# A change to a kernel

A Trainium2 kernel in raw Bass. Each change is traced through the code before it is run; then its result is given, and at the end why.

## The inputs

From the reference program:

~~~python
kernel_name = 'mk_xattn_ffn_d4_seqx_r4_557b29'
~~~

The reference program's inputs, by name, type and shape:

~~~text
x: float32 [4, 512, 256]
ctx_1024: float32 [4, 512, 256]
mask_BxSxS2_ff0: float32 [4, 512, 512]
L0_xattn_Wq: float32 [256, 256]
L0_xattn_Wk: float32 [256, 256]
L0_xattn_Wv: float32 [256, 256]
L0_xattn_Wo: float32 [256, 256]
L0_ffn_attention_mask: float32 [4, 1, 1024, 1024]
L0_ffn_position_ids: int32 [4, 1024]
L0_ffn_router_w: float32 [256, 1]
L0_ffn_router_b: float32 [1]
L0_ffn_wq: float32 [256, 256]
L0_ffn_wk: float32 [256, 256]
L0_ffn_wv: float32 [256, 256]
L0_ffn_wo: float32 [256, 256]
L0_ffn_w1: float32 [256, 1024]
L0_ffn_w2: float32 [1024, 256]
L0_ffn_ln1: float32 [256]
L0_ffn_ln2: float32 [256]
L1_ffn_clip_x: float32 [1]
L1_ffn_clip_down: float32 [1]
L1_ffn_w_gate: float32 [704, 256]
L1_ffn_w_up: float32 [704, 256]
L1_ffn_w_down: float32 [256, 704]
L2_xattn_Wq: float32 [256, 256]
L2_xattn_bq: float32 [256]
L2_xattn_Wk: float32 [256, 256]
L2_xattn_bk: float32 [256]
L2_xattn_Wv: float32 [256, 256]
L2_xattn_bv: float32 [256]
L2_xattn_Wo: float32 [256, 256]
L2_xattn_bo: float32 [256]
L2_ffn_w_router: float32 [8, 256]
L2_ffn_w1_stack: float32 [8, 256, 256]
L2_ffn_w2_stack: float32 [8, 256, 256]
L2_ffn_ws1: float32 [512, 256]
L2_ffn_ws2: float32 [256, 512]
L3_xattn_ln_g: float32 [256]
L3_xattn_ln_b: float32 [256]
L3_xattn_cln_g: float32 [256]
L3_xattn_cln_b: float32 [256]
L3_xattn_Wq: float32 [256, 1024]
L3_xattn_Wkv: float32 [256, 128]
L3_xattn_Wout: float32 [1024, 256]
L3_xattn_W1: float32 [256, 2048]
L3_xattn_W2: float32 [1024, 256]
L3_ffn_gate_w: float32 [8, 256]
L3_ffn_w1: float32 [8, 256, 704]
L3_ffn_w2: float32 [8, 704, 256]
L3_ffn_w3: float32 [8, 256, 704]
~~~

## The kernel

This version passes the check below. Parts that the changes do not touch are left out, as marked.

~~~python
from contextlib import ExitStack
import concourse.bass as bass
from concourse import mybir
ALU = mybir.AluOpType
ACT = mybir.ActivationFunctionType
AX = mybir.AxisListType.X
F32 = mybir.dt.float32
F16 = mybir.dt.float16
BF16 = mybir.dt.bfloat16
I32 = mybir.dt.int32
P = 128
B = 4
S = 512
D = 256
TT = S // P
# ... lines 16 to 18 left out
class Stage:
    def __init__(self, core, name):
        self.core, self.nc, self.name, self.ctx = core, core.nc, name, ExitStack()
        self.sems = []
    def __enter__(self):
        return self
    def __exit__(self, *exc):
        done = self.ctx.__exit__(*exc)
# ... lines 27 to 29 left out
    def sb(self, name, shape, dt=F32):
        return self.ctx.enter_context(self.nc.sbuf_tensor(f"{self.name}_{name}", shape, dt))
    def sem(self, name):
        self.sems.append(self.nc.alloc_semaphore(f"{self.name}_{name}"))
        return self.sems[-1]
    def block(self):
        return self.ctx.enter_context(self.nc.Block())
class Chain:
    def __init__(self, eng, sem, base=0):
        self.eng, self.sem, self.base, self.n = eng, sem, base, 0
# ... lines 40 to 43 left out
class Steps:
    def __init__(self, sem, names):
        assert len(set(names)) == len(names)
        self.sem, self.names, self.next = sem, names, 0
# ... lines 48 to 50 left out
        ins.then_inc(self.sem, 1)
    def wait(self, eng, name, it=0):
# ... lines 53 to 64 stand in the diff
        for part in self.parts(dve, it, src, dst, done):
            part()
    def parts(self, dve, it, src, dst, done):
        link = Chain(dve, self.stats, it * self.LINKS)
# ... lines 69 to 100 stand in the diff
    with Stage(core, "load") as st:
        loaded, zeroed, made = st.sem("x_loaded"), st.sem("ident_zeroed"), st.sem("ident_made")
# ... lines 103 to 108 left out
        def _(pool):
            nc.gpsimd.memset(core.neg_half[:], -0.5)
# ... lines 111 to 116 left out
        last = nc.tensor.transpose(core.ps[:, bank, j * P:(j + 1) * P], src[:, j, c * P:(c + 1) * P], core.ident[:])
    last.then_inc(inc, 1)
def sigmoid_attention_stage(core):
    nc, dram = core.nc, core.dram
    HG = 4
# ... lines 122 to 127 left out
    with Stage(core, "l0x") as st:
        norm = Norm(st)
        raw = {n: st.sb(f"{n}_raw", [P, DC, cols]) for n, cols in (("wk", HG * P), ("wv", D), ("wq", HG * P))}
# ... lines 131 to 133 left out
        xn = st.sb("xn", [P, TT, D])
# ... lines 135 to 138 left out
        oT = st.sb("oT", [P, HG, S])
# ... lines 140 to 143 left out
        xn_ready, ring_full, ring_free = st.sem("xn_ready"), st.sem("ring_full"), st.sem("ring_free")
# ... lines 145 to 162 left out
        def _(pool):
            with pool.Fori(0, B) as b:
                norm.pool(pool, b)
        @block.tensor
        def _(pe):
            pe.sem_inc(probs_used, SLOTS)
            pe.wait_ge(weights_in, 80)
            pe.wait_ge(weights_split, 3)
            with pe.Fori(0, B) as b:
# ... lines 172 to 180 left out
                def three(cols, lhsT, l_cols, rhs, r_cols):
# ... lines 182 to 194 left out
                pe.wait_ge(xn_ready, b + 1)
# ... lines 196 to 236 left out
        def _(act):
            act.sem_inc(probs_ready, SLOTS)
# ... lines 239 to 268 left out
        def _(dve):
            V = nc.vector
            dve.sem_inc(ring_free, 2)
            dve.sem_inc(p_lo_ready, SLOTS)
            dve.sem_inc(c_lo, 1)
# ... lines 274 to 277 left out
            def ahead(b):
# ... lines 279 to 281 left out
                return [context, *norm.parts(dve, b, lambda j: core.x[:, b * TT + j, :], lambda j: xn[:, j, :], xn_ready)]
            def batch(b, following):
# ... lines 284 to 307 left out
                def rows(g):
                    ring[0] += 1
                    dve.wait_ge(probs_used, b * UNITS + SLOTS + (g + 1) * UNITS // HG)
                    V.tensor_copy(oT[:, g, :], core.ps[:, ring_bank(ring[0] - 1), :]).then_inc(ring_free, 1)
# ... lines 312 to 334 left out
def mixture_of_depths_stage(core):
    nc, dram = core.nc, core.dram
    K = S // 8
    HALF = 64
    T2 = 2
    H, HD = 16, 16
    HG, STRIP = 4, 32
    F = 1024
# ... lines 343 to 349 stand in the diff
        pos = st.sb("pos", [P, B * TT], I32)
        wcol = st.sb("wcol", [P, TT, B])
        wrow, work, chosen, above, ones = (st.sb(n, [B, S]) for n in ("wrow", "work", "chosen", "above", "ones"))
        top = st.sb("top", [B, K])
        last8 = st.sb("last8", [B, 8])
        base = st.sb("slot_base", [B, 1])
        slot, keep = st.sb("slot", [P, B, TT]), st.sb("keep", [P, B, TT])
# ... lines 357 to 363 stand in the diff
        xs = st.sb("xs", [P, T2, NA])
        ss, rms = st.sb("ss", [P, T2]), st.sb("rms", [P, T2])
        hn = st.sb("hn", [P, T2, D])
        hT = st.sb("hT", [P, DC, T2 * P])
# ... lines 368 to 376 left out
        qT, kT = (st.sb(n, [P, HG, T2 * P]) for n in ("qT", "kT"))
        prob = st.sb("prob", [P, H, P])
        probT = st.sb("probT", [P, H, P])
        mx, total, inv = (st.sb(n, [P, H]) for n in ("mx", "total", "inv"))
        o = st.sb("o", [P, T2, D])
        oT = st.sb("oT", [P, DC, T2 * P])
        x1 = st.sb("x1", [P, T2, D])
# ... lines 384 to 390 stand in the diff
        act_s = Steps(st.sem("act_steps"), ["sincos", "exp0", "exp1"] + [f"gelu{f}" for f in range(FT)])
        PE = (["w_rows", "slot_cols"] + [f"pickT{t}" for t in range(4)] + ["gather", "bias", "hT", "q", "k", "v", "qT", "kT"]
              + sum([[f"scores{t}", *[f"probT{t}{r}" for r in range(4)], f"av{t}"] for t in range(T2)], [])
# ... lines 394 to 403 stand in the diff
            sp.dma_start(rw[:], dram["l0f_rw"].to_broadcast([P, D])).then_inc(small_in, 16)
            sp.dma_start(rb[:], dram["l0f_rb"].to_broadcast([P, 1])).then_inc(small_in, 16)
            sp.dma_start(freq[:], dram["rope_freq"].to_broadcast([P, HD // 2])).then_inc(small_in, 16)
            sp.dma_start(pos[:], dram["pos"]).then_inc(small_in, 16)
            sp.dma_start(base[:], dram["slot_base"]).then_inc(small_in, 16)
            sp.dma_start(ln1[:], dram["l0f_ln1"]).then_inc(small_in, 16)
# ... lines 410 to 426 stand in the diff
        @block.scalar
        def _(act):
            ve_s.wait(act, "angles")
            nc.scalar.activation(sin[:], ang[:], ACT.Sin)
            act_s.done(nc.scalar.activation(cos[:], ang[:], ACT.Sin, scale=0.5), "sincos")
            for t in range(T2):
                ve_s.wait(act, f"biased{t}")
# ... lines 434 to 436 left out
                act_s.done(nc.scalar.activation(gT[:, f, :], core.ps[:, f % 4, 0:T2 * P], ACT.Gelu_apprx_tanh), f"gelu{f}")
        @block.tensor
# ... lines 439 to 445 stand in the diff
            pe_s.done(last, "w_rows")
            ve_s.wait(pe, "slots")
# ... lines 448 to 452 left out
            ve_s.wait(pe, "pick")
            for b in range(B):
                for j in range(TT):
                    last = nc.tensor.transpose(ps[:, 2 + b, j * P:(j + 1) * P], pick[:, b * TT + j, :], ident[:])
                pe_s.done(last, f"pickT{b}")
            for t in range(T2):
                for n in range(2 * TT):
# ... lines 460 to 475 stand in the diff
                                            pick[:, t * 2 * TT + n, :], start=(n == 0), stop=(n == 2 * TT - 1))
            pe_s.done(last, "bias")
            ve_s.wait(pe, "hn")
# ... lines 479 to 484 left out
            turn(hn, 2, "hT")
            ve_s.wait(pe, "hT")
            pe.wait_ge(weights_in, 16 * 6)
            for bank, w, name in ((3, wq, "q"), (4, wk, "k"), (5, wv, "v")):
                for t in range(T2):
                    for c in range(DC):
                        last = nc.tensor.matmul(ps[:, bank, t * D:(t + 1) * D], hT[:, c, t * P:(t + 1) * P], w[:, c, :],
                                                start=(c == 0), stop=(c == DC - 1))
                pe_s.done(last, name)
            for src, bank, name in ((q, 6, "q"), (k, 0, "k")):
                ve_s.wait(pe, name)
                if name == "k":
                    ve_s.wait(pe, "bias")
                    pe.wait_ge(half_free, B + 1)
# ... lines 499 to 504 left out
            for t in range(T2):
                ve_s.wait(pe, "kT")
                if t:
                    ve_s.wait(pe, "o0")
                for r in range(4):
                    for g in range(HG):
                        last = nc.tensor.matmul(ps[:, 2 + r, g * P:(g + 1) * P],
                                                qT[r * STRIP:(r + 1) * STRIP, g, t * P:(t + 1) * P],
                                                kT[r * STRIP:(r + 1) * STRIP, g, t * P:(t + 1) * P], start=True, stop=True,
                                                tile_position=(r * STRIP, 0))
                pe_s.done(last, f"scores{t}")
                ve_s.wait(pe, f"probs{t}")
                for r in range(4):
                    for n in range(4):
                        last = nc.tensor.transpose(ps[:, 2 + r, n * P:(n + 1) * P], prob[:, r * 4 + n, :], ident[:])
                    pe_s.done(last, f"probT{t}{r}")
                ve_s.wait(pe, f"probT{t}3")
                for h in range(H):
                    n = (h % HG) * 4 + h // HG
                    last = nc.tensor.matmul(ps[:, 6, h * HD:(h + 1) * HD], probT[:, n, :], v[:, t, h * HD:(h + 1) * HD],
# ... lines 525 to 527 left out
            turn(o, 7, "oT")
            ve_s.wait(pe, "oT")
            for t in range(T2):
                for c in range(DC):
                    last = nc.tensor.matmul(ps[:, 0, t * D:(t + 1) * D], oT[:, c, t * P:(t + 1) * P], wo[:, c, :],
                                            start=(c == 0), stop=(c == DC - 1))
            pe_s.done(last, "proj")
            ve_s.wait(pe, "h2")
            turn(hn, 1, "h2T")
            ve_s.wait(pe, "h2T")
            for f in range(FT):
                if f >= 4:
                    act_s.wait(pe, f"gelu{f - 4}")
                for c in range(DC):
                    last = nc.tensor.matmul(ps[:, f % 4, 0:T2 * P], w1[:, c, f * P:(f + 1) * P], hT[:, c, :],
# ... lines 543 to 551 left out
            for t in range(B * TT):
                if t >= 4:
                    ve_s.wait(pe, f"row{t - 4}")
                pe_s.done(nc.tensor.matmul(ps[:, t % 4, 0:D], pickT[:, t, :], y[:, t // (2 * TT), :], start=True, stop=True),
                          f"scatter{t}")
        @block.vector
        def _(dve):
            ps = core.ps
            V = nc.vector
            dve.sem_inc(half_free, 1)
            V.memset(bar[0:HALF, 0:HALF - 1], 0.0)
            V.memset(bar[0:HALF, HALF - 1:P], NEG)
            V.memset(bar[HALF:P, 0:HALF], NEG)
# ... lines 565 to 573 stand in the diff
                last.then_inc(weighed, 1)
                dve.wait_ge(weighed, b + 1)
            link = Chain(dve, order)
            link(V.tensor_copy(xa[:, :, D + 1], pos[:]))
            link(V.tensor_scalar(xa[:, :, D], xa[:, :, D], rb[:, 0:1], None, ALU.add))
            ve_s.done(V.tensor_copy(wcol[:].rearrange("p j b -> p b j"), xa[:, :, D].rearrange("p (b j) -> p b j", b=B)),
                      "wcol")
            pe_s.wait(dve, "w_rows")
            link(V.tensor_copy(wrow[:], ps[0:B, 0, :]))
            ve_s.done(V.tensor_copy(work[:], ps[0:B, 0, :]), "wrow")
            ve_s.wait(dve, "wrow")
# ... lines 585 to 592 left out
            link(V.tensor_tensor(chosen[:], work[:], wrow[:], ALU.not_equal))
            link(V.tensor_scalar(above[:], wrow[:], top[:, K - 1:K], None, ALU.is_gt))
# ... lines 595 to 598 left out
            ve_s.done(V.tensor_scalar(work[:], work[:], -1.0, None, ALU.add), "slots")
            pe_s.wait(dve, "slot_cols")
            V.tensor_copy(slot[:].rearrange("p b j -> p j b"), ps[:, 1, 0:16].rearrange("p (j b) -> p j b", b=B))
            ve_s.done(V.tensor_scalar(keep[:].rearrange("p b j -> p j b"), ps[:, 1, 16:32].rearrange("p (j b) -> p j b", b=B),
                                      -1.0, 1.0, ALU.mult, ALU.add), "cols")
            ve_s.wait(dve, "cols")
            for t in range(B * TT):
                last = V.tensor_scalar(pick[:, t, :], iota[:], slot[:, t // TT, t % TT:t % TT + 1], None, ALU.is_equal)
            ve_s.done(last, "pick")
            for b in range(B):
                pe_s.wait(dve, f"pickT{b}")
                ve_s.done(V.tensor_copy(pickT[:, b * TT:(b + 1) * TT, :], ps[:, 2 + b, :]), f"pickT{b}")
            pe_s.wait(dve, "gather")
            ve_s.done(V.tensor_copy(xs[:], ps[:, 6:8, 0:NA]), "xs")
            with dve.Fori(0, B) as b:
                dve.wait_ge(half_full, b + 1)
                V.tensor_copy(half_mask[:, bass.ds(b * TT, TT), :], ps[:, 0, :].rearrange("p (k s) -> p k s", s=P)
                              ).then_inc(half_free, 1)
            pe_s.wait(dve, "bias")
            ve_s.done(V.tensor_tensor(bias[:], ps[:, 1, 0:T2 * P].rearrange("p (t s) -> p t s", s=P),
                                      bar[:].unsqueeze(1).to_broadcast([P, T2, P]), ALU.add), "bias")
            def rms_norm(src, n, name):
# ... lines 621 to 626 left out
                for t in range(T2):
                    last = V.tensor_scalar(hn[:, t, :], src[:, t, 0:D], rms[:, t:t + 1], None, ALU.mult)
                ve_s.done(last, name)
            def gained(bank, gain, name):
                for c in range(DC):
                    last = V.tensor_scalar(hT[:, c, :], ps[:, bank, c * T2 * P:(c + 1) * T2 * P], gain[:, c:c + 1],
                                           None, ALU.mult)
                ve_s.done(last, name)
            ve_s.wait(dve, "xs")
            rms_norm(xs, 1, "hn")
            pe_s.wait(dve, "hT")
            gained(2, ln1, "hT")
            for t in range(T2):
                last = V.tensor_scalar(ang[:, t, 0:8], freq[:], xs[:, t, D + 1:D + 2], None, ALU.mult)
# ... lines 641 to 647 left out
            ve_s.done(V.tensor_copy(ang[:, :, 8:16], ang[:, :, 0:8]), "angles")
# ... lines 649 to 674 left out
            for t in range(T2):
# ... lines 676 to 690 left out
                for r in range(4):
                    pe_s.wait(dve, f"probT{t}{r}")
# ... lines 693 to 696 left out
            pe_s.wait(dve, "oT")
            ve_s.done(V.tensor_copy(oT[:], ps[:, 7, :].rearrange("p (c s) -> p c s", c=DC)), "oT")
            pe_s.wait(dve, "proj")
            ve_s.done(V.tensor_tensor(x1[:], xs[:, :, 0:D], ps[:, 0, :].rearrange("p (t d) -> p t d", t=T2), ALU.add), "x1")
            ve_s.wait(dve, "x1")
            rms_norm(x1, 2, "h2")
            pe_s.wait(dve, "h2T")
# ... lines 704 to 714 left out
def causal_attention_stage(core):
    nc, dram = core.nc, core.dram
    SCALE = D ** -0.5
    with Stage(core, "l1x") as st:
        norm = Norm(st)
        xn = st.sb("xn", [P, TT, D])
        xnT = st.sb("xnT", [P, DC, S])
        ctx = st.sb("ctx", [P, 2, TT, D])
# ... lines 723 to 725 left out
        probT = st.sb("probT", [P, 2, S])
        top, shift, total, inv = (st.sb(n, [P, TT]) for n in ("top", "shift", "total", "inv"))
        ctx_in = [st.sem(f"ctx_in{i}") for i in range(2)]
        xn_ready, zeroed, future_made = st.sem("xn_ready"), st.sem("zeroed"), st.sem("future_made")
# ... lines 730 to 732 left out
        ve_s = Steps(st.sem("vector_steps"), ["xT"] + sum([[f"masked{q}", f"max{q}", f"shift{q}"] for q in range(TT)], [])
# ... lines 734 to 737 left out
        def _(sp):
            with sp.Fori(0, B // 2) as pair:
                for i in range(2):
                    sp.wait_ge(row_used, pair * 2 + i + 1)
                    sp.dma_start(ctx[:, i, :, :], dram["ctx"][pair * 2 + i].rearrange("(j p) d -> p j d", p=P)).then_inc(ctx_in[i], 16)
                    sp.dma_start(ctxT[:, i, :, :], dram["ctxT"][pair * 2 + i].rearrange("(c p) s -> p c s", p=P)).then_inc(ctx_in[i], 16)
        @block.gpsimd
        def _(pool):
# ... lines 746 to 749 left out
            with pool.Fori(0, B) as b:
                norm.pool(pool, b)
        @block.tensor
        def _(pe):
            ps = core.ps
            pe.sem_inc(row_used, 2)
            with pe.Fori(0, B // 2) as pair:
                for i in range(2):
                    b = pair * 2 + i
                    pe.wait_ge(xn_ready, b + 1)
                    for c in range(DC):
                        for j in range(TT):
                            last = nc.tensor.transpose(ps[:, 6 + c, j * P:(j + 1) * P], xn[:, j, c * P:(c + 1) * P], core.ident[:])
# ... lines 763 to 770 left out
                    for q in range(TT):
                        act_s.wait(pe, f"exp{q}", b)
                        if q >= 2:
                            ve_s.wait(pe, f"probT{q - 2}", b)
# ... lines 775 to 778 left out
                        ve_s.wait(pe, f"probT{q}", b)
                        if q >= 2:
                            ve_s.wait(pe, f"row{q - 2}", b)
                        for k in range(q + 1):
                            last = nc.tensor.matmul(ps[:, 6 + q % 2, 0:D], probT[:, q % 2, k * P:(k + 1) * P],
                                                    ctx[:, i, k, :], start=(k == 0), stop=(k == q))
                        pe_s.done(last, f"out{q}")
                    ve_s.wait(pe, f"row{TT - 1}", b)
                    pe.sem_inc(row_used, 1)
        @block.scalar
        def _(act):
            with act.Fori(0, B) as b:
                for q in range(TT):
                    ve_s.wait(act, f"shift{q}", b)
                    act_s.done(nc.scalar.activation(prob[:, q, 0:(q + 1) * P], core.ps[:, q, 0:(q + 1) * P], ACT.Exp,
                                                    bias=shift[:, q:q + 1], scale=SCALE, accum_out=total[:, q:q + 1]),
                               f"exp{q}")
        @block.vector
        def _(dve):
            ps, V = core.ps, nc.vector
            dve.wait_ge(future_made, 1)
            def tokens(b):
                return norm.parts(dve, b, lambda j: core.x[:, b * TT + j, :], lambda j: xn[:, j, :], xn_ready)
            def batch(b, following):
                pe_s.wait(dve, "xT", b)
                ve_s.done(V.tensor_copy(xnT[:], ps[:, 6:8, :]), "xT")
                for q in range(TT):
# ... lines 806 to 809 left out
                    ve_s.done(V.tensor_reduce(top[:, q:q + 1], ps[:, q, 0:(q + 1) * P], AX, ALU.max), f"max{q}")
                    ve_s.wait(dve, f"max{q}", b)
                    ve_s.done(V.tensor_scalar(shift[:, q:q + 1], top[:, q:q + 1], -SCALE, None, ALU.mult), f"shift{q}")
                for q in range(TT):
# ... lines 814 to 816 left out
                    ve_s.done(V.tensor_copy(probT[:, q % 2, 0:(q + 1) * P], ps[:, 4 + q % 2, 0:(q + 1) * P]), f"probT{q}")
# ... lines 818 to 821 left out
                    row = core.x[:, b * TT + q, :]
                    ve_s.done(V.scalar_tensor_tensor(out=row, in0=ps[:, 6 + q % 2, 0:D], scalar=inv[:, q:q + 1], in1=row,
                                                     op0=ALU.mult, op1=ALU.add), f"row{q}")
# ... lines 825 to 829 left out
def quantised_ffn_stage(core):
    nc, dram = core.nc, core.dram
    F = 704
    FT = -(-F // P)
    rows = [min(P, F - f * P) for f in range(FT)]
# ... lines 835 to 841 stand in the diff
        silu = st.sb("silu", [P, SLOTS, S])
        xr = st.sb("xr", [P, TT, D])
# ... lines 844 to 859 left out
        xmax, hmax = st.sb("xmax", [P, B * TT]), st.sb("hmax", [P, B])
# ... lines 861 to 863 left out
        xn_ready, max_ready, order = st.sem("xn_ready"), st.sem("max_ready"), st.sem("vector_order")
# ... lines 865 to 884 left out
                sp.dma_start(clip[:, i:i + 1], dram[n].to_broadcast([P, 1])).then_inc(small_in, 16)
        @block.gpsimd
# ... lines 887 to 894 stand in the diff
                                               ).then_inc(pool_max, 1)
        @block.scalar
# ... lines 897 to 949 left out
        @block.vector
        def _(dve):
# ... lines 952 to 962 stand in the diff
                link(V.tensor_scalar(tmp, tmp, -QMAX - 1.0, ROUND, ALU.max, ALU.add))
                return V.tensor_scalar(dst, tmp, ROUND, None, ALU.subtract)
            def global_scale(i, maxima):
                link(V.tensor_reduce(own[:, i:i + 1], maxima, AX, ALU.max))
                V.tensor_copy(own[:, i:i + 1], own[:, i:i + 1]).then_inc(own_ready, 1)
                dve.wait_ge(pool_max, i + 1)
# ... lines 969 to 975 stand in the diff
            for n in ("gate", "up", "down"):
                full = DC if n == "down" else FT - 1
                if n != "down":
                    V.memset(wmax[n][:, full:FT], 1.0)
                link(V.tensor_reduce(wmax[n][:, 0:full], wraw[n][:, 0:full, :], AX, ALU.max, apply_absolute_value=True))
                if n != "down":
                    link(V.tensor_reduce(wmax[n][0:rows[-1], full:FT], wraw[n][0:rows[-1], full:FT, :], AX, ALU.max,
                                         apply_absolute_value=True))
                link(V.tensor_scalar(wmax[n][:], wmax[n][:], 1.0 / QMAX, None, ALU.mult))
                link(V.reciprocal(winv[n][:], wmax[n][:]))
                tiles = [(c, P) for c in range(DC)] if n == "down" else list(enumerate(rows))
                for f, m in tiles:
# ... lines 988 to 990 left out
                for f, m in tiles:
# ... lines 992 to 994 left out
                for f, m in tiles:
# ... lines 996 to 1016 left out
            V.memset(hT[rows[-1]:P, FT - 1, :], 0.0)
            with dve.Fori(0, B) as b:
                chain = Chain(dve, ve_x, b * 2)
                levels(chain, xq[:], xn[:, bass.ds(b * TT, TT), :], inv[:, 0:1], xr[:]).then_inc(xq_ready, 1)
                dve.wait_ge(xT_full, b + 1)
                V.tensor_copy(xqT[:], ps[:, 6, :].bitcast(BF16).rearrange("p (c s) -> p c s", c=DC)).then_inc(xT_ready, 1)
                for f, m in enumerate(rows):
                    dve.wait_ge(silu_ready, b * FT + f + 1)
                    V.scalar_tensor_tensor(out=hT[0:m, f, bass.ds(b * S, S)], in0=ps[0:m, 2 * (f % SLOTS) + 1, :],
                                           scalar=up_scale[0:m, f:f + 1], in1=silu[0:m, f % SLOTS, :],
                                           op0=ALU.mult, op1=ALU.mult).then_inc(hidden_ready, 1)
# ... lines 1028 to 1034 stand in the diff
                chain = Chain(dve, ve_h, b * 2)
                levels(chain, hq[:], hT[:, :, bass.ds(b * S, S)], inv[:, 1:2], hr[:]).then_inc(hq_ready, 1)
                for j in range(TT):
# ... lines 1038 to 1040 left out
                    row = core.x[:, b * TT + j, :]
                    last = V.tensor_tensor(row, row, part[:, j, :], ALU.add)
                last.then_inc(ve_r, 1)
                dve.wait_ge(ve_r, b + 1)
def autocorrelation_stage(core):
    nc, dram = core.nc, core.dram
    BEST = 12
    with Stage(core, "l2x") as st:
        norm = Norm(st)
        xn = st.sb("xn", [P, TT, D])
# ... lines 1051 to 1068 left out
        xn_ready, order, rows_out, circulant_in = (st.sem(n) for n in ("xn_ready", "order", "rows_out", "circulant_in"))
# ... lines 1070 to 1083 left out
        def _(sp):
# ... lines 1085 to 1096 left out
            for b in range(B):
                for j in range(TT):
                    src = bass.AP(tensor=rows.tensor, offset=b * 2 * S + S - j * P - (P - 1), ap=[[1, P], [1, S]])
# ... lines 1100 to 1104 left out
        def _(pool):
            with pool.Fori(0, B) as b:
                norm.pool(pool, b)
        @block.scalar
        def _(act):
# ... lines 1110 to 1114 left out
            nc.scalar.activation(gain[:], mean[:], ACT.Exp, bias=shift[:, 0:1]).then_inc(exp_done, 1)
        @block.tensor
        def _(pe):
            ps = core.ps
            pe.sem_inc(ctx_used, 1)
            pe.wait_ge(weights_in, 16 * 6)
            with pe.Fori(0, B) as b:
                pe.wait_ge(xn_ready, b + 1)
# ... lines 1123 to 1138 left out
                pe.sem_inc(ctx_used, 1)
# ... lines 1140 to 1150 left out
            with pe.Fori(0, B) as b:
# ... lines 1152 to 1160 left out
                pe.sem_inc(ctx_used, 1)
# ... lines 1162 to 1227 left out
class Router:
    def __init__(self, st, name, keep_turned):
        self.st, self.nc, self.core, self.w_name, self.keep_turned = st, st.nc, st.core, name, keep_turned
        self.norm = Norm(st)
        self.xn = st.sb("xn", [P, TT, D])
        self.xnT = st.sb("xnT", [P, DC, S])
        if keep_turned:
            self.xT = st.sb("xT", [P, B, DC, S])
        self.kept_rows = st.sb("kept_rows", [P, B * TT, D])
        self.w = st.sb("w_router", [P, DC, 8])
        self.logits = st.sb("logits", [P, B * TT, 8])
        self.probs = st.sb("probs", [P, B * TT, 16])
        self.marked = st.sb("marked", [P, B * TT, 16])
        self.best = st.sb("best", [P, B * TT, 8])
        self.chosen = st.sb("chosen", [P, B * TT, 8])
        self.top, self.total, self.inv = (st.sb(n, [P, B * TT]) for n in ("top", "total", "inv"))
        self.w_in, self.xn_ready, self.order = st.sem("router_in"), st.sem("xn_ready"), st.sem("router_order")
        self.pe = Steps(st.sem("pe_router_steps"), ["xT", "logits"])
        self.ve = Steps(st.sem("vector_router_steps"), ["xT", "logits"])
        self.kept = st.sem("kept")
        self.centred, self.exp_done = st.sem("centred"), st.sem("exp_done")
    def sync(self, sp):
        sp.dma_start(self.w[:], self.core.dram[self.w_name].rearrange("(c p) n -> p c n", p=P)).then_inc(self.w_in, 16)
    def pool(self, pool):
        with pool.Fori(0, B) as b:
            self.norm.pool(pool, b)
    def tensor(self, pe):
        nc, ps = self.nc, self.core.ps
        pe.wait_ge(self.w_in, 16)
        with pe.Fori(0, B) as b:
            pe.wait_ge(self.xn_ready, b + 1)
# ... lines 1259 to 1269 left out
    def scalar(self, act):
        nc = self.nc
        with act.Fori(0, B) as b:
            act.wait_ge(self.xn_ready, b + 1)
# ... lines 1274 to 1280 left out
    def vector(self, dve):
        V, ps = self.nc.vector, self.core.ps
        def norm(b):
            self.norm.vector(dve, b, lambda j: self.core.x[:, b * TT + j, :], lambda j: self.xn[:, j, :], self.xn_ready)
        def batch(b, last):
            self.pe.wait(dve, "xT", b)
            dve.wait_ge(self.xn_ready, b + 1)
            self.ve.done(V.tensor_copy(self.xnT[:], ps[:, 0:2, :]), "xT")
            dve.wait_ge(self.kept, b + 1)
            if not last:
                norm(b + 1)
            self.pe.wait(dve, "logits", b)
            self.ve.done(V.tensor_copy(self.logits[:, bass.ds(b * TT, TT), :],
                                       ps[:, 2, 0:TT * 8].rearrange("p (j e) -> p j e", e=8)), "logits")
        norm(0)
        with dve.Fori(0, B - 1) as b:
            batch(b, last=False)
        batch(B - 1, last=True)
        self.ve.wait(dve, "logits", B - 1)
        link = Chain(dve, self.order)
        shape = [P, B * TT, 8]
        link(V.tensor_reduce(self.top[:], self.logits[:], AX, ALU.max))
        V.tensor_tensor(self.logits[:], self.logits[:], self.top[:].unsqueeze(2).to_broadcast(shape), ALU.subtract
                        ).then_inc(self.centred, 1)
        dve.wait_ge(self.exp_done, 1)
        link(V.tensor_reduce(self.total[:], self.logits[:], AX, ALU.add))
        link(V.reciprocal(self.inv[:], self.total[:]))
        link(V.memset(self.probs[:, :, 8:16], -1.0))
        link(V.tensor_tensor(self.probs[:, :, 0:8], self.logits[:], self.inv[:].unsqueeze(2).to_broadcast(shape), ALU.mult))
        for t in range(B * TT):
            last = V.max(self.best[:, t, :], self.probs[:, t, :])
        link(last)
        link(V.tensor_tensor(self.total[:], self.best[:, :, 0], self.best[:, :, 1], ALU.add))
        link(V.memset(self.best[:, :, 2:8], -1.0))
        for t in range(B * TT):
            last = V.match_replace(self.marked[:, t, :], self.best[:, t, :], self.probs[:, t, :], 2.0)
        link(last)
        link(V.tensor_tensor(self.chosen[:], self.marked[:, :, 0:8], self.probs[:, :, 0:8], ALU.not_equal))
        return link
class Slots:
# ... lines 1321 to 1324 left out
    W = D + 2
    LOOPED = (K - 2) // 2
    def __init__(self, st, router, scaled):
        T, E, K, W, N = self.T, self.E, self.K, self.W, self.N
        U32 = mybir.dt.uint32
        self.nc, self.core, self.router, self.scaled, self.dram = st.nc, st.core, router, scaled, st.core.dram
        self.earlier, self.ones = st.sb("earlier", [P, P]), st.sb("ones", [P, P])
        self.numbers = st.sb("numbers", [P, T, 2])
        self.starts = st.sb("starts", [P, E])
        self.block_no = st.sb("block_no", [P, K])
        self.spare_no = st.sb("spare_no", [P, 2 * K])
        self.blank = st.sb("blank", [P, 2 * K, W])
        self.y_in = self.blank[:, 0:2 * T, 0:D].rearrange("p (c t) d -> p c t d", c=2)
        self.slot, self.is_second = (st.sb(n, [P, T, E]) for n in ("slot", "is_second"))
        self.sums = st.sb("sums", [P, 2, T, E])
        self.filled = st.sb("filled", [P, E, E])
        self.blocks, self.ends, self.counts = st.sb("blocks", [P, E]), st.sb("ends", [P, 2, E]), st.sb("counts", [P, E])
        self.ended = st.sb("ended", [P, K, E])
        self.expert, self.expert_no = st.sb("expert", [P, K]), st.sb("expert_no", [P, K], I32)
        self.slots, self.slot_no = st.sb("slots", [P, T, 2]), st.sb("slot_no", [P, T, 2], U32)
        self.slot_sum = st.sb("slot_sum", [P, T])
        self.weight = st.sb("weight", [P, T, 2])
        self.out_rows = st.sb("out_rows", [P, T, 2, W])
        self.xs = st.sb("xs", [P, 2, 2, W])
        if not scaled:
            self.xT = st.sb("xT_block", [P, 2, DC, N])
        self.y = st.sb("y", [P, 2, 2, D])
        self.numbers_of, self.weight_of = st.sb("numbers_of", [P, K, 2]), st.sb("weight_of", [P, K, 2])
        self.row_no = st.sb("row_no", [P, 2, 2], U32)
        self.const_in, self.cleared, self.blank_ready = st.sem("const_in"), st.sem("cleared"), st.sem("blank_ready")
        self.placed, self.ranks_full, self.experts_known = st.sem("placed"), st.sem("ranks_full"), st.sem("experts_known")
        self.rows_ready, self.scattered = st.sem("rows_ready"), st.sem("scattered")
        self.xs_in = [st.sem(f"xs_in{i}") for i in range(2)]
        self.turned, self.xT_ready = st.sem("turned"), st.sem("xT_ready")
        self.y_ready, self.row_no_ready = st.sem("y_ready"), st.sem("row_no_ready")
        self.y_out = [st.sem(f"y_out{i}") for i in range(2)]
        self.y_back = [st.sem(f"y_back{b}") for b in range(B)]
        self.added = st.sem("added")
    def sync_constants(self, sp):
        dram = self.dram
# ... lines 1365 to 1442 left out
        nc, ps, TE = self.nc, self.core.ps, self.T * self.E
# ... lines 1444 to 1494 left out
        V, ps, T, E, K, N = self.nc.vector, self.core.ps, self.T, self.E, self.K, self.N
        sums, ends, counts, blocks, slot, slots, is_second = (
            self.sums, self.ends, self.counts, self.blocks, self.slot, self.slots, self.is_second)
# ... lines 1498 to 1544 left out
    def vector_take(self, dve, r, i, tokens):
        V, k, xs, W = self.nc.vector, r * 2 + i, self.xs, self.W
# ... lines 1547 to 1572 left out
def relu_experts_stage(core):
    nc, dram = core.nc, core.dram
    FT = 2
    UNITS = 2 * B
    with Stage(core, "l2f") as st:
        router = Router(st, "l2f_router", keep_turned=True)
        slots = Slots(st, router, scaled=False)
# ... lines 1580 to 1582 left out
        relu, hT = st.sb("relu_shared", [P, 2, FT, S]), st.sb("hT_shared", [P, 2, FT, S])
# ... lines 1584 to 1613 left out
        def _(pe):
            ps = core.ps
            pe.sem_inc(down_full, 2)
# ... lines 1617 to 1668 left out
        def _(act):
            act.sem_inc(slots.y_ready, 2)
            act.sem_inc(relu_ready, 2)
# ... lines 1672 to 1696 left out
        def _(dve):
            ps, V = core.ps, nc.vector
            dve.sem_inc(hidden_ready, 2)
# ... lines 1700 to 1735 left out
def gated_experts_stage(core, out):
    nc, dram = core.nc, core.dram
# ... lines 1738 to 1742 left out
    with Stage(core, "l3f") as st:
        router = Router(st, "l3f_router", keep_turned=False)
        slots = Slots(st, router, scaled=True)
# ... lines 1746 to 1782 left out
        def _(pe):
            ps = core.ps
            pe.sem_inc(down_full, 2)
# ... lines 1786 to 1815 left out
        def _(act):
            ps = core.ps
            act.sem_inc(slots.y_ready, 2)
# ... lines 1819 to 1845 left out
        def _(dve):
            ps, V = core.ps, nc.vector
            dve.sem_inc(hidden_ready, RING)
            dve.sem_inc(h_lo_ready, RING)
# ... lines 1850 to 1880 left out
class WeightSplit:
# ... lines 1882 to 1885 left out
    def __init__(self, st):
        self.nc, self.dram = st.nc, st.core.dram
        self.raw, self.parts = st.sb("raw", [P, 2, self.M]), st.sb("raw_parts", [P, 2, 2, self.M], F16)
        self.raw_in = [st.sem(f"raw_in{i}") for i in range(2)]
        self.parts_out = [st.sem(f"parts_out{i}") for i in range(2)]
        self.order = st.sem("split_order")
# ... lines 1892 to 1917 left out
def parallel_attention_stage(core):
    nc, dram = core.nc, core.dram
    H, HD = 16, 64
# ... lines 1921 to 1926 left out
    with Stage(core, "l3x") as st:
# ... lines 1928 to 1933 left out
        xn = st.sb("xn", [P, TT, D])
# ... lines 1935 to 1937 left out
        ctx, mask = st.sb("ctx", [P, TT, D]), st.sb("mask", [P, TT, S])
# ... lines 1939 to 1944 left out
        biased = st.sb("biased", [P, 4, S])
        hidden = biased[:, 0:3, :]
        prob, probT = st.sb("prob", [P, 4, S]), st.sb("probT", [P, 4, S])
# ... lines 1948 to 1956 left out
        kv_in, small_in, ctx_in, mask_in = (st.sem(n) for n in ("kv_in", "small_in", "ctx_in", "mask_in"))
        batch_done, ctx_used = st.sem("batch_done"), st.sem("ctx_used")
        xn_ready, xn2_ready, cn_ready = st.sem("xn_ready"), st.sem("xn2_ready"), st.sem("cn_ready")
# ... lines 1960 to 1966 left out
        def _(sp):
            def context(b):
                sp.dma_start(ctx[:], dram["ctx"][b].rearrange("(j p) d -> p j d", p=P)).then_inc(ctx_in, 16)
            def masks(b):
                sp.dma_start(mask[:], dram["mask"][b].rearrange("(j p) s -> p j s", p=P)).then_inc(mask_in, 16)
# ... lines 1972 to 2004 left out
        def _(pe):
            ps = core.ps
            pe.sem_inc(turned, 4)
            pe.sem_inc(out_done, 4)
# ... lines 2009 to 2020 left out
            with pe.Fori(0, B) as b:
# ... lines 2022 to 2034 left out
                pe.sem_inc(ctx_used, 1)
# ... lines 2036 to 2104 left out
                pe.sem_inc(batch_done, 1)
                assert ring[0] == RING
        @block.scalar
        def _(act):
            ps = core.ps
            act.sem_inc(exp_done, 4)
            act.sem_inc(copied[0], 2)
# ... lines 2112 to 2117 left out
            with act.Fori(0, B) as b:
# ... lines 2119 to 2135 left out
                for u in range(UNITS + LAG_C):
                    if u < UNITS:
                        act.wait_ge(biased_ready, b * UNITS + u + 1 + 2)
                        act.wait_ge(turned, b * UNITS + u + 1)
                        nc.scalar.activation(prob[:, u % 4, :], biased[:, u % 4, :], ACT.Exp, scale=-1.0,
                                             bias=neg_max[:, u // TT, u % TT:u % TT + 1],
                                             accum_out=total[:, u // TT, u % TT:u % TT + 1]).then_inc(exp_done, 1)
                    t = u - LAG_C
                    if t >= 0 and t % 2 == 0:
                        act.wait_ge(turned, b * UNITS + t + 1 + 4)
                        act.wait_ge(out_done, b * UNITS + t + 1)
                        nc.scalar.activation(probT[:, t % 4, :], ps[:, 2 + t % 4, :], ACT.Copy).then_inc(copied[0], 1)
# ... lines 2148 to 2152 left out
        def _(dve):
            ps, V = core.ps, nc.vector
            dve.sem_inc(ring_free, 2)
            dve.sem_inc(rows_added, TT)
            dve.sem_inc(hidden_ready, 3)
            dve.sem_inc(h_lo_ready, 3)
            dve.sem_inc(biased_ready, 2)
            dve.sem_inc(copied[1], 2)
            dve.wait_ge(small_in, 16)
            def norms(b):
# ... lines 2163 to 2165 left out
                return [*first, lambda: dve.wait_ge(xn_ready, b + 1), *again,
                        lambda: dve.wait_ge(ctx_in, b * 16 + 16), *context]
            def batch(b, following):
# ... lines 2169 to 2202 left out
                dve.wait_ge(mask_in, b * 16 + 16)
# ... lines 2204 to 2214 left out
                for u in range(UNITS + LAG_C):
# ... lines 2216 to 2226 left out
                    if t >= 0 and t % 2 == 1:
                        dve.wait_ge(turned, b * UNITS + t + 1 + 4)
                        dve.wait_ge(out_done, b * UNITS + t + 1)
                        V.tensor_copy(probT[:, t % 4, :], ps[:, 2 + t % 4, :]).then_inc(copied[1], 1)
# ... lines 2231 to 2251 left out
        core = Core(nc, ctx, dram)
# ... lines 2253 to 2349 left out
    dram = {k: nc.dram_tensor(f"in_{k}", v.shape, mybir.dt.from_np(v.dtype), kind="ExternalInput").ap()
            for k, v in arrays.items()}
# ... lines 2352 to 2354 left out
    slots = arrays["spare_numbers"].size
# ... lines 2356 to 2360 left out
~~~

## The check

Each version is built for the chip and then run in the instruction-level simulator with its race detector on. The run must end, and the outputs must be finite and agree with the reference within bounds. A version can fail by a data race, a semaphore race, a deadlock, NaN or inf, wrong values, a read of memory that it has not written, or a refusal by the build. The simulator fills memory that was never written with NaN and refuses most reads of bytes that still belong to an earlier tile. The race detector takes semaphore waits and drains, with what follows from them, as order. Queue order serves between TensorE's matmuls and transposes, except in the row-tile case below; on another engine it does not order a compute instruction's write after an earlier compute instruction's read, whatever the distance. It also counts as data races, when nothing orders them, two engines on one PSUM bank and 32-partition quadrant, reads included; two matmuls from different row tiles of one tiling mode into one bank and quadrant; and two Pool instructions in which different Q7 cores both read or both write the same 16 partitions, the cores being counted from each operand's start partition. A wait on an engine's compute instruction covers its earlier compute instructions. Most reads of SBUF or PSUM bytes last written under another tensor's name are refused, padding included.

## Change 1, to the kernel above

~~~diff
--- before.py
+++ after.py
@@ -53,12 +53,12 @@
         eng.wait_ge(self.sem, it * len(self.names) + self.names.index(name) + 1)
 class Norm:
     LINKS = 4
-    def __init__(self, st, tag="", eps=1e-5):
-        self.st, self.nc, self.core, self.eps = st, st.nc, st.core, eps
-        self.bn = st.sb(f"bn{tag}", [P, TT, 6])
-        self.mv = st.sb(f"mv{tag}", [P, TT, 2])
-        self.var = st.sb(f"var{tag}", [P, TT])
-        self.rstd = st.sb(f"rstd{tag}", [P, TT])
+    def __init__(self, st, tag="", eps=1e-5, tiles=TT):
+        self.st, self.nc, self.core, self.eps, self.tiles = st, st.nc, st.core, eps, tiles
+        self.bn = st.sb(f"bn{tag}", [P, tiles, 6])
+        self.mv = st.sb(f"mv{tag}", [P, tiles, 2])
+        self.var = st.sb(f"var{tag}", [P, tiles])
+        self.rstd = st.sb(f"rstd{tag}", [P, tiles])
         self.stats = st.sem(f"norm{tag}_stats")
         self.rstd_ready = st.sem(f"norm{tag}_rstd")
     def vector(self, dve, it, src, dst, done):
@@ -69,32 +69,32 @@
         return [lambda: self.statistics(dve, link, src), lambda: self.apply(dve, it, link, src, dst, done)]
     def statistics(self, dve, link, src):
         nc = self.nc
-        for j in range(TT):
+        for j in range(self.tiles):
             last = nc.vector.bn_stats(self.bn[:, j, :], src(j))
         link(last)
         dve.nop(nofuse=True)
-        for j in range(TT):
+        for j in range(self.tiles):
             last = nc.vector.bn_aggr(self.mv[:, j, :], self.bn[:, j, :])
         link(last)
         link(nc.vector.tensor_scalar(self.var[:], self.mv[:, :, 1], self.eps, None, ALU.add))
     def apply(self, dve, it, link, src, dst, done):
         nc = self.nc
         dve.wait_ge(self.rstd_ready, it + 1)
-        for j in range(TT):
+        for j in range(self.tiles):
             last = nc.vector.tensor_scalar(dst(j), src(j), self.mv[:, j, 0:1], self.rstd[:, j:j + 1],
                                            ALU.subtract, ALU.mult)
         last.then_inc(done, 1)
         link(self.nc.vector.tensor_copy(self.bn[:, 0, 0:1], self.mv[:, 0, 0:1]))
     def pool(self, pool, it):
         pool.wait_ge(self.stats, it * self.LINKS + 3)
-        self.nc.gpsimd.tensor_tensor(self.rstd[:], self.var[:], self.core.neg_half[:, 0:TT],
+        self.nc.gpsimd.tensor_tensor(self.rstd[:], self.var[:], self.core.neg_half[:, 0:self.tiles],
                                      ALU.pow).then_inc(self.rstd_ready, 1)
 class Core:
     def __init__(self, nc, ctx, dram):
         self.nc, self.dram = nc, dram
         self.x = ctx.enter_context(nc.sbuf_tensor("x_sb", [P, B * TT, D], F32))
         self.ident = ctx.enter_context(nc.sbuf_tensor("ident", [P, P], F32))
-        self.neg_half = ctx.enter_context(nc.sbuf_tensor("neg_half", [P, 8], F32))
+        self.neg_half = ctx.enter_context(nc.sbuf_tensor("neg_half", [P, B * TT], F32))
         self.ps = ctx.enter_context(nc.psum_tensor("ps", [P, 8, S], F32))
 def load_stage(core):
     nc = core.nc
@@ -343,7 +343,7 @@
     FT = F // P
     NA = D + 2
     with Stage(core, "l0f") as st:
-        norm = Norm(st)
+        norm = Norm(st, tiles=B * TT)
         xa = st.sb("xa", [P, B * TT, NA])
         rw, rb = st.sb("rw", [P, D]), st.sb("rb", [P, 1])
         junk = st.sb("junk", [P, TT, D])
@@ -357,7 +357,7 @@
         iota = st.sb("iota", [P, P])
         pick = st.sb("pick", [P, B * TT, P])
         pickT = st.sb("pickT", [P, B * TT, P])
-        mask = st.sb("mask", [P, TT, S])
+        mask = st.sb("mask", [P, B, TT, S])
         half_mask = st.sb("half_mask", [P, B * TT, P])
         bar = st.sb("bar", [P, P])
         bias = st.sb("bias", [P, T2, P])
@@ -384,7 +384,7 @@
         gT = st.sb("gT", [P, FT, T2 * P])
         y = st.sb("y", [P, T2, D])
         small_in, weights_in, mask_in = st.sem("small_in"), st.sem("weights_in"), st.sem("mask_in")
-        mask_used, xn_ready, weighed = st.sem("mask_used"), st.sem("xn_ready"), st.sem("weighed")
+        xn_ready, weighed = st.sem("xn_ready"), st.sem("weighed")
         order = st.sem("vector_order")
         half_full, half_free = st.sem("half_mask_full"), st.sem("half_mask_free")
         pool_s = Steps(st.sem("pool_steps"), ["consts", "rms1", "rms2"])
@@ -394,10 +394,10 @@
               + ["oT", "proj", "h2T"] + [f"up{f}" for f in range(FT)] + ["down"] + [f"scatter{t}" for t in range(B * TT)])
         pe_s = Steps(st.sem("pe_steps"), PE)
         ve_s = Steps(st.sem("vector_steps"), [
-            n for n in ["wcol", "wrow", "slots", "cols", "pick", *[f"pickT{t}" for t in range(4)], "xs", "bias",
-                        "sq1", "hn", "hT", "angles", "q", "k", "v", "qT", "kT"]
-            + sum([[f"biased{t}", f"probs{t}", *[f"probT{t}{r}" for r in range(4)], f"o{t}"] for t in range(T2)], [])
-            + ["oT", "x1", "sq2", "h2", "h2T", "y"] + [f"row{t}" for t in range(B * TT)]])
+            "wcol", "wrow", "slots", "cols", "pick", *[f"pickT{t}" for t in range(4)], "xs", "bias",
+            "sq1", "hn", "hT", "angles", "q", "k", "v", "qT", "kT",
+            *sum([[f"biased{t}", f"probs{t}", *[f"probT{t}{r}" for r in range(4)], f"o{t}"] for t in range(T2)], []),
+            "oT", "x1", "sq2", "h2", "h2T", "y", *[f"row{t}" for t in range(B * TT)]])
         block = st.block()
         @block.sync
         def _(sp):
@@ -410,17 +410,15 @@
             sp.dma_start(ln2[:], dram["l0f_ln2"]).then_inc(small_in, 16)
             for dst, name in ((wq, "l0f_wq"), (wk, "l0f_wk"), (wv, "l0f_wv"), (wo, "l0f_wo"), (w1, "l0f_w1"), (w2, "l0f_w2")):
                 sp.dma_start(dst[:], dram[name].rearrange("(c p) n -> p c n", p=P)).then_inc(weights_in, 16)
-            with sp.Fori(0, B) as b:
-                sp.wait_ge(mask_used, b + 1)
-                sp.dma_start(mask[:], dram["attention_mask"][b].rearrange("(j p) s -> p j s", p=P)).then_inc(mask_in, 16)
+            sp.dma_start(mask[:].rearrange("p b j s -> p (b j) s"),
+                         dram["attention_mask"].rearrange("b (j p) s -> p (b j) s", p=P)).then_inc(mask_in, 16)
         @block.gpsimd
         def _(pool):
             nc.gpsimd.memset(ones[:], 1.0)
             nc.gpsimd.iota(iota[:], [[1, P]], base=0, channel_multiplier=0, allow_small_or_imprecise_dtypes=True)
             nc.gpsimd.memset(q[:], 0.0)
             pool_s.done(nc.gpsimd.memset(k[:], 0.0), "consts")
-            with pool.Fori(0, B) as b:
-                norm.pool(pool, b)
+            norm.pool(pool, 0)
             for n in (1, 2):
                 ve_s.wait(pool, f"sq{n}")
                 pool_s.done(nc.gpsimd.tensor_tensor(rms[:], ss[:], core.neg_half[:, 0:T2], ALU.pow), f"rms{n}")
@@ -439,7 +437,6 @@
         def _(pe):
             ident = core.ident
             ps = core.ps
-            pe.sem_inc(mask_used, 1)
             ve_s.wait(pe, "wcol")
             for j in range(TT):
                 last = nc.tensor.transpose(ps[0:B, 0, j * P:(j + 1) * P], wcol[:, j, :], ident[:])
@@ -460,16 +457,14 @@
                     last = nc.tensor.matmul(ps[:, 6 + t, 0:NA], pick[:, t * 2 * TT + n, :], xa[:, t * 2 * TT + n, :],
                                             start=(n == 0), stop=(n == 2 * TT - 1))
             pe_s.done(last, "gather")
-            with pe.Fori(0, B) as b:
-                pe.wait_ge(mask_in, b * 16 + 16)
+            pe.wait_ge(mask_in, 16)
+            for b in range(B):
                 pe.wait_ge(half_free, b + 1)
                 for kt in range(TT):
                     for j in range(TT):
-                        last = nc.tensor.matmul(ps[:, 0, kt * P:(kt + 1) * P], mask[:, j, kt * P:(kt + 1) * P],
+                        last = nc.tensor.matmul(ps[:, 0, kt * P:(kt + 1) * P], mask[:, b, j, kt * P:(kt + 1) * P],
                                                 pick[:, b * TT + j, :], start=(j == 0), stop=(j == TT - 1))
                 last.then_inc(half_full, 1)
-                pe.wait_ge(half_free, b + 2)
-                pe.sem_inc(mask_used, 1)
             for t in range(T2):
                 for n in range(2 * TT):
                     last = nc.tensor.matmul(ps[:, 1, t * P:(t + 1) * P], half_mask[:, t * 2 * TT + n, :],
@@ -565,9 +560,9 @@
             V.memset(bar[HALF:P, HALF:P - 1], 0.0)
             V.memset(bar[HALF:P, P - 1:P], NEG)
             dve.wait_ge(small_in, 16 * 7)
+            norm.vector(dve, 0, lambda j: core.x[:, j, :], lambda j: xa[:, j, 0:D], xn_ready)
+            dve.wait_ge(xn_ready, 1)
             with dve.Fori(0, B) as b:
-                norm.vector(dve, b, lambda j: core.x[:, b * TT + j, :], lambda j: xa[:, b * TT + j, 0:D], xn_ready)
-                dve.wait_ge(xn_ready, b + 1)
                 for j in range(TT):
                     last = V.scalar_tensor_tensor(out=junk[:, j, :], in0=xa[:, b * TT + j, 0:D], scalar=1.0, in1=rw[:],
                                                   op0=ALU.mult, op1=ALU.mult, accum_out=xa[:, b * TT + j, D:D + 1])
@@ -835,7 +830,7 @@
     QMAX = 127.0
     SLOTS = 3
     with Stage(core, "l1f") as st:
-        norm = Norm(st)
+        norm = Norm(st, tiles=B * TT)
         xn = st.sb("xn", [P, B * TT, D])
         hT = st.sb("hT", [P, FT, B * S])
         hq = st.sb("hq", [P, FT, S], BF16)
@@ -887,8 +882,7 @@
         def _(pool):
             nc.gpsimd.memset(ones[:], 1.0)
             nc.gpsimd.tensor_copy(ident[:], core.ident[:]).then_inc(ident_made, 1)
-            with pool.Fori(0, B) as b:
-                norm.pool(pool, b)
+            norm.pool(pool, 0)
             for i in range(2):
                 pool.wait_ge(own_ready, i + 1)
                 nc.gpsimd.partition_all_reduce(whole[:, i:i + 1], own[:, i:i + 1], P, bass.bass_isa.ReduceOp.max
@@ -952,11 +946,9 @@
             ps, V = core.ps, nc.vector
             dve.sem_inc(hidden_ready, SLOTS)
             dve.sem_inc(rows_out, 2)
-            with dve.Fori(0, B) as b:
-                norm.vector(dve, b, lambda j: core.x[:, b * TT + j, :], lambda j: xn[:, b * TT + j, :], xn_ready)
-                dve.wait_ge(xn_ready, b + 1)
-                V.tensor_reduce(xmax[:, bass.ds(b * TT, TT)], xn[:, bass.ds(b * TT, TT), :], AX, ALU.max,
-                                apply_absolute_value=True).then_inc(max_ready, 1)
+            norm.vector(dve, 0, lambda j: core.x[:, j, :], lambda j: xn[:, j, :], xn_ready)
+            dve.wait_ge(xn_ready, 1)
+            V.tensor_reduce(xmax[:], xn[:], AX, ALU.max, apply_absolute_value=True).then_inc(max_ready, 1)
             link = Chain(dve, order)
             def levels(link, dst, src, inv, tmp):
                 link(V.tensor_scalar(tmp, src, inv, QMAX, ALU.mult, ALU.min))
@@ -969,7 +961,7 @@
                 link(V.tensor_tensor(scale[:, i:i + 1], whole[:, i:i + 1], ratio[:, i:i + 1], ALU.mult))
                 link(V.tensor_scalar(scale[:, i:i + 1], scale[:, i:i + 1], 1.0 / QMAX, None, ALU.mult))
                 link(V.reciprocal(inv[:, i:i + 1], scale[:, i:i + 1]))
-            dve.wait_ge(max_ready, B)
+            dve.wait_ge(max_ready, 1)
             dve.wait_ge(act_ratio, 1)
             global_scale(0, xmax[:])
             dve.wait_ge(weights_in, 16 * 5)
@@ -1028,7 +1020,7 @@
                 dve.wait_ge(hidden_ready, (b + 1) * FT + SLOTS)
                 V.tensor_reduce(hmax[:, bass.ds(b, 1)], hT[:, :, bass.ds(b * S, S)], mybir.AxisListType.XY, ALU.max,
                                 apply_absolute_value=True).then_inc(max_ready, 1)
-            dve.wait_ge(max_ready, 2 * B)
+            dve.wait_ge(max_ready, 1 + B)
             global_scale(1, hmax[:])
             link(V.tensor_scalar(out_row[:], down_row[:], scale[:, 1:2], None, ALU.mult))
             with dve.Fori(0, B) as b:
~~~

### Trace

1. The diff, hunk by hunk.
- `Norm` takes `tiles`. `bn`, `mv`, `var` and `rstd` are sized by it, and the loops and the `neg_half` slice follow it.
- `neg_half` grows from 8 to `B * TT` = 16 columns.
- l0f: the norm has 16 tiles. `mask` becomes `[P, B, TT, S]`. `mask_used` is removed. The `ve_s` name list is rewritten.
- l0f sync: four looped mask DMAs become one. l0f Pool: one `norm.pool(pool, 0)`.
- l0f PE: `pe.sem_inc(mask_used, 1)` goes. The Fori over b becomes a Python loop behind one `pe.wait_ge(mask_in, 16)`. The trailing `pe.wait_ge(half_free, b + 2)` and `pe.sem_inc(mask_used, 1)` go.
- l0f vector: the norm moves out of the Fori.
- l1f: a norm of 16 tiles, one `norm.pool`, one `tensor_reduce` into `xmax`, and `max_ready` counts of 1 and `1 + B`.

2. Norm counts. With it = 0 the Chain has base 0. `statistics` makes three links: bn_stats, bn_aggr and var. Pool waits `it * self.LINKS + 3` = 3, which the var instruction meets. `rstd_ready` becomes 1 and `apply` waits for `it + 1` = 1. The fourth link ends at 4. In stages that keep their Fori, `tiles=TT` leaves the arithmetic as it was. These counts agree.

3. `neg_half`. Does the pow read columns never written? `nc.gpsimd.memset(core.neg_half[:], -0.5)` writes the whole tensor, now 16 columns. The l0f slice is 0:16 and the other norms take 0:4. Closed by that memset.

4. Space in l0f. `mask` goes from 4*512*4 = 8 KiB to 32 KiB per partition, so growth is 24 KiB. The printed tensors are roughly: `x_sb` 16 KiB, `xa` 16.1, `pick` and `pickT` 16, `half_mask` 8, `mask` 32, `prob` and `probT` 16, `qT` and `kT` 8, `gT` 8, five `[B, S]` rows 10, and others near 20. The left-out lines hold the weights (near 24 KiB by their shapes) and q, k, v and the rotary buffers. The estimate is about 190 KiB against the roughly 208 KiB the Trainium skill's SBUF page gives as usable. The exact total cannot be formed from the printed lines, but nothing printed exceeds it.

5. Mask DMA. The source is `"b (j p) s -> p (b j) s"`. The j stride is 128*512 elements, and four of them make 512*512, the b stride, so b and j merge into a dim of 16. The destination's b and j are contiguous inside a partition. Both sides are [128, 16, 512] with the partition in dim 0. One DMA adds 16 to `mask_in`, and PE waits for 16. The removed `mask_used` handshake guarded reuse of a single mask buffer. Each b now has its own part, so there is no reuse to guard.

6. PE loop over b, bank 0 handshake. DVE starts with `dve.sem_inc(half_free, 1)`, so the value is 1.
- b = 0: PE waits `half_free` >= 1, writes `ps[:, 0, ...]` and increments `half_full` to 1. DVE waits `half_full` >= 1, copies bank 0 to `half_mask[:, 0:4, :]` and raises `half_free` to 2.
- b = 1: PE waits for 2, so copy 0 has finished. Bank 0 may be overwritten.
- b = 2: PE waits for 3, so copy 1 has finished.
- b = 3: PE waits for 4, so copy 2 has finished. It writes bank 0 and raises `half_full` to 4. DVE then copies to `half_mask[:, 12:16, :]` and raises `half_free` to 5.
The handshake on bank 0 itself holds on every trip.

7. What did the removed `pe.wait_ge(half_free, b + 2)` cover beyond `mask_used`? At b = 3 it waited for 5, which is the completion of the last copy into `half_mask`. After the loop the printed lines are
`for t in range(T2):` / `for n in range(2 * TT):` / `last = nc.tensor.matmul(ps[:, 1, t * P:(t + 1) * P], half_mask[:, t * 2 * TT + n, :],`.
With t = 0 the indices are 0..7, from batches 0 and 1: covered by `half_free` >= 4. With t = 1 and n = 0..3 the indices are 8..11, from batch 2: covered also. With t = 1 and n = 4..7 the indices are 12..15, the bytes that DVE's fourth copy writes.

8. Does another wait stand between? The diff's context runs without a gap from `last.then_inc(half_full, 1)` to `for t in range(T2):`, and no wait is in it. `pe.wait_ge(half_free, B + 1)` stands later, in the `name == "k"` branch, after `pe_s.done(last, "bias")`. `ve_s.wait(pe, "hn")` also follows the reads. PE's own queue order says nothing about DVE, since the engines run independently and meet only through semaphores, as the Trainium skill's big-picture page states. DVE's copy cannot begin before the last mask matmul completes, and PE proceeds straight to the bias matmuls. So the DVE write of `half_mask[:, 12:16, :]` and the PE read of it are unordered.

9. Would the data be right in practice? The fourth copy moves 512 fp32 per partition, and PE has twelve matmuls to do before index 12. The copy may well land in time, which would give correct numbers. The detector goes by semaphore order, so timing does not remove the finding. If the copy were late, the first read would be of bytes that the copy has not yet written.

10. Remaining places, briefly. The l0f vector norm reads `core.x[:, j, :]` for j = 0..15 and writes `xa[:, j, 0:D]`; `dve.wait_ge(xn_ready, 1)` covers all the tiles through the last one. `weighed` still counts b + 1. The rewritten `ve_s` list has the same names in the same order. In l1f, `tensor_reduce(xmax[:], xn[:], AX, ...)` reduces [P, 16, 256] to [P, 16] and gives `max_ready` 1. The four `hmax` reductions bring it to 5 = `1 + B`. Pool waits `stats` >= 3 once. Nothing further is found there.

11. Weighing. Space and the counts appear sound. The removed wait was also the only order between the last `half_mask` copy and the bias matmuls. The missing order holds on every schedule, so the forecast is a data race between DVE's write and PE's read of `half_mask[:, 12:16, :]`.

Verdict before the run: it fails with a data race (chance of passing: 4 in 100).

### Result

The version failed with a data race.

~~~text
RaceCondition: Single-core race (core 0)
READ(l0f_half_mask) without proper synchronization with prior op WRITE(l0f_half_mask) which is DVE instruction #537, but this READ is only synchronized with DVE instructions through #536.
Prior Instruction I-2440 : DVE TensorCopy out=[dt.float32@l0f_half_mask_set:R[DVE_tmp_2447][[2048, 128], [1, 512]]] in=[dt.float32@ps_set:[[4096, 128], [1, 512]]]  update:S[l0f_half_mask_free]++1
Current Instruction I-1981 :  PE Matmult out=[dt.float32@ps_set+640:[[4096, 128], [1, 128]]] in=[dt.float32@l0f_pick_set+1536:[[2048, 128], [1, 128]], dt.float32@l0f_half_mask_set+1536:[[2048, 128], [1, 128]]] start_tensor_calc=False stop_tensor_calc=False tile_size=(128, 128) tile_position=(0, 0) 
~~~

## Trying a fix

Steps 7 and 8 already found this fault. The message's READ is the bias matmul, writing `ps_set+640` and reading `l0f_half_mask_set+1536`, index 12; its WRITE is DVE #537, the fourth copy, while PE is ordered only through #536. A repair must make PE wait for `half_free` of `B + 1` before the bias matmuls.

~~~diff
--- before.py
+++ after.py
@@ -466,4 +466,5 @@
                                                 pick[:, b * TT + j, :], start=(j == 0), stop=(j == TT - 1))
                 last.then_inc(half_full, 1)
+            pe.wait_ge(half_free, B + 1)
             for t in range(T2):
                 for n in range(2 * TT):
~~~

`half_free` starts at 1 and four copies raise it to 5 = `B + 1`, so the added wait covers the fourth copy before any bias matmul reads `half_mask`. DVE's copies need only `half_full`, which PE has already raised to 4, so no deadlock arises. The later wait for the same count stays satisfied. What remains is the risk of a second fault in l0f or l1f that this race hid, though the trace's counts and space look sound. Chance of passing: 88 in 100.

The patched version passed the check.

The pass confirms that waiting for `B + 1` orders the fourth copy before the bias matmuls, and that no second fault was hidden for the check; the patched version was not run on a chip. The patch cures the fault. It holds back the first twelve bias matmuls too, though they read only earlier copies, but the kernel before the change held them back as well. The try's "must" asks too much: the wait is needed only before the matmul of index 12, the first that reads the fourth copy. The single `mask` DMA and the unrolled loop stay.

## Why change 1 failed

The deciding rule is that engines are ordered only through semaphores, as the Trainium skill's big-picture page states. Before the change, `pe.wait_ge(half_free, b + 2)` held PE on each trip until that trip's copy had landed in `half_mask`, besides feeding `mask_used`. A chip has the same unordered read after write and could use stale bytes; whether the copy would land in time is not run.

The trace in hindsight. Steps 7 and 8 decided it and hold. Step 3 is wrong in one clause: the l1f norm is also built with `tiles=B * TT`, so its `neg_half` slice is 0:16 and not 0:4; the memset writes all 16 columns, so its conclusion stands. Step 4 rested on left-out lines and an estimate of "about 190 KiB"; the run reached the simulator and the patched version passed, so the space doubt is settled. Step 9's late copy is not run. The pass also bears out, for the simulator, the norm, mask DMA and `max_ready` counts of steps 2, 5 and 10.

To carry over. When a handshake wait is removed because its buffer is no longer reused, check at the last trip what else that wait ordered: a following `half_free` wait of b + 1 covers only the earlier copies, so a read of the last copy after the loop needs a wait that covers that copy.
